# A change to a kernel

A Trainium2 kernel in raw Bass for eight cores. Each change is traced through the code before it is run; then its result is given, and at the end why.

## The inputs

From the reference program:

~~~python
kernel_name = 'mk_xattn_seq_d2_seqx_r8_c4b142'
~~~

The reference program's inputs, by name, type and shape, before any split over the cores:

~~~text
x: float32 [16, 256, 128]
ctx_768: float32 [16, 64, 96]
L0_xattn_pre_w1: float32 [96, 128]
L0_xattn_pre_w2: float32 [128, 128]
L0_xattn_norm_w: float32 [4, 128]
L0_xattn_in_proj_w: float32 [4, 512, 128]
L0_xattn_conv_w: float32 [4, 256, 4]
L0_xattn_conv_b: float32 [4, 256]
L0_xattn_x_proj_w: float32 [4, 40, 256]
L0_xattn_dt_proj_w: float32 [4, 256, 8]
L0_xattn_dt_proj_b: float32 [4, 256]
L0_xattn_A_log: float32 [4, 256, 16]
L0_xattn_D_param: float32 [4, 256]
L0_xattn_out_proj_w: float32 [4, 128, 256]
L0_xattn_final_norm_w: float32 [128]
L1_xattn_Wq1: float32 [128, 1024]
L1_xattn_Wk1: float32 [128, 1024]
L1_xattn_Wv1: float32 [128, 1024]
L1_xattn_Wo1: float32 [1024, 128]
L1_xattn_bo1: float32 [128]
L1_xattn_Wq2: float32 [128, 1024]
L1_xattn_Wk2: float32 [96, 1024]
L1_xattn_Wv2: float32 [96, 1024]
L1_xattn_Wo2: float32 [1024, 128]
L1_xattn_bo2: float32 [128]
L1_xattn_Wp: float32 [128, 1024]
L1_xattn_bp: float32 [1024]
L1_xattn_Wf: float32 [512, 128]
L1_xattn_bf: float32 [128]
L1_xattn_g1: float32 [128]
L1_xattn_b1: float32 [128]
L1_xattn_g2: float32 [128]
L1_xattn_b2: float32 [128]
L1_xattn_g3: float32 [128]
L1_xattn_b3: float32 [128]
~~~

## The kernel

This version passes the check below. Parts that the changes do not touch are left out, as marked.

~~~python
import concourse.bass as bass
# ... lines 2 to 8 stand in the diff
CORES = 8
P = 128
B = 16 // CORES
S = 256
SC = 64
T = S + SC
CD = 96
L = 4
DI = 256
NH = DI // P
NS = 16
DC = 4
DR = 8
EPS = 1e-5
# ... lines 23 to 42 stand in the diff
    with ctx:
        def sb(name, shape, dt=fp32):
# ... lines 45 to 52 stand in the diff
        cw = sb("cw", [P, L, DC, DI])
        Wxp = sb("Wxp", [P, L, NH, XPW])
        Wdt = sb("Wdt", [P, L, DI])
        Wop = sb("Wop", [P, L, NH, P])
        al = sb("al", [P, L * NH * NS])
        ch = sb("ch", [P, L, NCH])
        A = sb("A", [P, L * NH * NS])
        pre = sb("pre", [P, B * SC])
        sq = sb("sq", [P, T])
# ... lines 62 to 93 stand in the diff
        fin_x, fin_xc, fin_scaled = sem("fin_x"), sem("fin_xc"), sem("fin_scaled")
        block = ctx.enter_context(nc.Block())
        def first_needed(U):
# ... lines 97 to 102 stand in the diff
        def _(sp):
            for dst, src in ((w1[:], dram["pre_w1"]), (ctxT[:], dram["ctxT"]), (w2[:], dram["pre_w2"])):
                sp.dma_start(dst, src).then_inc(pre_in, 16)
            sp.dma_start(H[:, :, SC:T], dram["xT"]).then_inc(x_in, 16)
            for dst, src in ((ones[:], dram["ones"]), (ch[:], dram["ch"]), (al[:], dram["al"])):
                sp.dma_start(dst, src).then_inc(small_in, 16)
            def weights(l):
                for dst, src in ((ip[:, l], dram["ip"][l]), (cw[:, l], dram["cw"](l))):
                    sp.dma_start(dst, src).then_inc(front_in[l], 16)
# ... lines 112 to 137 stand in the diff
                nc.gpsimd.tensor_tensor(yg[:, h, t0:], yg[:, h, t0:], sz[:, U % 2, h, t0:],
                                        ALU.mult).then_inc(g_ready, 1)
            def times_c(U, i):
# ... lines 141 to 168 stand in the diff
            act.wait_ge(pre_mm, 1)
            nc.scalar.activation(pre[:], psP[0][:, 0:B * SC], ACT.Silu).then_inc(pre_act, 1)
            act.wait_ge(pre_mm, 2)
            nc.scalar.activation(H[:, :, 0:SC], psP[1][:, 0:B * SC].rearrange("p (b t) -> p b t", t=SC),
                                 ACT.Copy).then_inc(pre_act, 1)
            nc.scalar.preload_act_table_set("natural_log_exp_and_others")
            act.wait_ge(consts_set, 1)
            act.wait_ge(small_in, 16 * 3)
            nc.scalar.activation(A[:], al[:], ACT.Exp).then_inc(a_exp, 1)
            act.wait_ge(a_exp, 1)
            nc.scalar.activation(A[:], A[:], ACT.Copy, scale=-1.0).then_inc(a_ready, 1)
            def evac(f, q, out, func=ACT.Identity, t0=0, **kw):
                act.wait_ge(proj_done, f * NU + q + 1)
                nc.scalar.activation(out, psP[q % 2][:out.shape[0], t0:T], func, **kw).then_inc(proj_evac, 1)
            def square(f):
                if f < B:
                    act.wait_ge(x_in, 16)
                    act.wait_ge(pre_act, 2)
                else:
                    act.wait_ge(h_updated, f - B + 1)
                nc.scalar.activation(sq[:], seq(f), ACT.Square).then_inc(sq_ready, 1)
# ... lines 190 to 302 stand in the diff
                nc.vector.tensor_tensor(seq(U)[:, t0:], seq(U)[:, t0:], psP[0][:, t0:T],
# ... lines 304 to 324 stand in the diff
                nc.vector.scalar_tensor_tensor(X[:, fb], H[:, fb, SC:T], vec[:, V_FN:V_FN + 1], frs, ALU.mult,
                                               ALU.mult).then_inc(fin_x, 1)
            def fin_centre():
                dve.wait_ge(fin_sum, 2)
                nc.vector.scalar_tensor_tensor(fxc, fsum, -1.0 / P, X[:, fb], ALU.mult, ALU.add).then_inc(fin_xc, 1)
            def fin_scale():
                dve.wait_ge(fin_rs, 2)
                nc.vector.scalar_tensor_tensor(fxc, fxc, vec[:, V_G:V_G + 1], frs, ALU.mult,
                                               ALU.mult).then_inc(fin_scaled, 1)
# ... lines 334 to 364 stand in the diff
        @block.tensor
        def _(pe):
            pe.wait_ge(pre_in, 16 * 3)
            nc.tensor.matmul(psP[0][:, 0:B * SC], w1[:], ctxT[:], start=True, stop=True).then_inc(pre_mm, 1)
            pe.wait_ge(pre_act, 1)
            nc.tensor.matmul(psP[1][:, 0:B * SC], w2[:], pre[:], start=True, stop=True).then_inc(pre_mm, 1)
            pe.wait_ge(pre_act, 2)
            pe.wait_ge(consts_set, 1)
            pe.wait_ge(zero_set, 1)
            pe.wait_ge(small_in, 16 * 3)
            def use(f, q):
                if f * NU + q >= 2:
                    pe.wait_ge(proj_evac, f * NU + max(q - 1, 0))
                return psP[q % 2]
            def rms(f):
                bank = use(f, U_RMS)
                pe.wait_ge(sq_ready, f + 1)
                nc.tensor.matmul(bank[:, 0:T], ones[:], sq[:], start=True, stop=True).then_inc(proj_done, 1)
            def in_x(f, h):
                bank = use(f, U_XI + h)
                pe.wait_ge(xn_ready, f + 1)
                pe.wait_ge(folded, f // B + 1)
                for t in range(DC):
                    last = nc.tensor.matmul(bank[:, 0:T], cw[:, f // B, t, h * P:(h + 1) * P], xn[:, t:t + T],
                                            start=(t == 0), stop=(t == DC - 1))
                last.then_inc(proj_done, 1)
            def in_z(f, h):
                t0 = first_needed(f)
                bank = use(f, U_Z[h])
                nc.tensor.matmul(bank[:, t0:T], ip[:, f // B, DI + h * P:DI + (h + 1) * P], xn[:, DC - 1 + t0:],
                                 start=True, stop=True).then_inc(proj_done, 1)
            def x_proj(f):
                bank = use(f, U_XP)
                pe.wait_ge(proj_evac, f * NU + U_XI + NH)
                pe.wait_ge(proj_in[f // B], 16 * 3)
                for h in range(NH):
                    last = nc.tensor.matmul(bank[0:XPW, 0:T], Wxp[:, f // B, h, :], u[:, f % 2, h, :],
                                            start=(h == 0), stop=(h == NH - 1))
                last.then_inc(proj_done, 1)
            def dt_proj(f, h):
                bank = use(f, U_DT + h)
                pe.wait_ge(proj_evac, f * NU + U_XP + 1)
# ... lines 407 to 442 stand in the diff
                t0 = first_needed(U)
                if h == 0:
                    pe.wait_ge(proj_evac, min(U + 2, STEPS) * NU)
                    if U == STEPS - 1:
                        pe.wait_ge(h_updated, U)
                pe.wait_ge(g_ready, U * NH + h + 1)
                last = nc.tensor.matmul(psP[0][:, t0:T], Wop[:, U // B, h, :], yg[:, h, t0:],
                                        start=(h == 0), stop=(h == NH - 1))
                if h == NH - 1:
                    last.then_inc(out_done, 1)
            def fin_sums(j):
                if j == 0:
                    pe.wait_ge(proj_evac, STEPS * NU)
                if j == 1:
                    pe.wait_ge(fin_x, 1)
                else:
                    pe.wait_ge(fin_sq, 1 + j // 2)
                nc.tensor.matmul(fsum, ones[:], X[:, fb] if j == 1 else fsq, start=True, stop=True).then_inc(fin_sum, 1)
            rms(0)
            in_x(0, 0)
            in_x(0, 1)
            in_z(0, 0)
            in_z(0, 1)
# ... lines 466 to 513 stand in the diff
            out_proj(STEPS - 1, 1)
HEADS = 16
DH = 64
INNER = HEADS * DH
PAIRS = HEADS // 2
QT = S // P
FFI = 4 * P
FC = FFI // P
TOK = B * S
QSCALE = DH ** -0.5
V_FN, V_G, V_B, V_BO, V_BF, V_BP, NVEC = 0, 1, 4, 7, 9, 10, 18
NQKV = 12
RINGP = 4
HALF = PAIRS // 2
CG = 2 * QT
def attention_phase(nc, H, X, XN, eye, ones, ctxT, vec, wq, wk, wv, wo, load, ca, ff, out):
    ctx = ExitStack()
    with ctx:
        def sb(name, shape):
            return ctx.enter_context(nc.sbuf_tensor(name, shape, fp32))
        def sem(name):
            return ctx.enter_context(nc.semaphore("at_" + name))
        def bank(name):
            return ctx.enter_context(nc.psum_tensor("at_" + name, [P, BANK], fp32))
        wq2, wk2, wv2, wo2 = ca
        wp, wf = ff
        eps = sb("at_eps", [P, 1])
        hsq, hrs = sb("hsq", [P, S]), sb("hrs", [P, S])
        xc, xsq, rs = sb("xc", [P, B, S]), sb("xsq", [P, B, S]), sb("at_rs", [P, B, S])
# ... lines 543 to 548 left out
        kT, vT = sb("kT", [P, PAIRS, B * SC]), sb("vT", [P, PAIRS, B * SC])
        G = sb("G", [P, B, PAIRS, 2, SC])
        VW = sb("VW", [P, B, PAIRS, P])
        cmax = sb("cmax", [P, CG, HEADS // 2])
        csum, cinv = sb("csum", [P, CG, HEADS // 2]), sb("cinv", [P, CG, HEADS // 2])
        cp = sb("cp", [P, CG, HEADS // 2, SC])
# ... lines 555 to 557 left out
        bS, bT, bO = ([bank(f"{n}{i}") for i in range(2)] for n in "STO")
        bR, bW = bank("R"), bank("W")
        ca_in, ff_in, stored = sem("ca_in"), sem("ff_in"), sem("stored")
        eps_set, h_sq, h_sum, h_ln, h_rs, x_ready = (sem(n) for n in ("eps_set", "h_sq", "h_sum", "h_ln", "h_rs",
                                                                     "x_ready"))
        mean_sum, xc_ready, sq_ready, var_sum = (sem(n) for n in ("mean_sum", "xc_ready", "sq_ready", "var_sum"))
        ln_done, rs_ready, scaled, xn_ready = (sem(n) for n in ("ln_done", "rs_ready", "scaled", "xn_ready"))
        proj_done, q_evac, kv_evac = sem("proj_done"), sem("q_evac"), sem("kv_evac")
        s_done, max_done, exp_done = sem("s_done"), sem("max_done"), sem("exp_done")
# ... lines 567 to 574 left out
        f_done, y_done = sem("f_done"), sem("y_done")
# ... lines 576 to 586 left out
        def _(sp):
# ... lines 588 to 598 left out
        def _(pool):
            nc.gpsimd.memset(eps[:], EPS).then_inc(eps_set, 1)
            nc.gpsimd.tensor_tensor(hsq[:], H[:, 1, SC:T], H[:, 1, SC:T], ALU.mult).then_inc(h_sq, 1)
            def normalise(h):
                pool.wait_ge(rinv_done, h + 1)
                r = h % RINGP
                nc.gpsimd.tensor_tensor(pr[:, r], pr[:, r], rinv[:, :, h % HEADS:h % HEADS + 1].broadcast_to([P, QT, S]),
                                        ALU.mult).then_inc(norm_done, 1)
# ... lines 607 to 616 left out
        def _(pe):
# ... lines 618 to 620 left out
            def mean(which, b):
                if which == 0:
                    pe.wait_ge(x_ready, b)
                    dst = bT[b]
                else:
                    pe.wait_ge(wo_evac if which == 1 else co_evac, b + 1)
                    dst = bR
                nc.tensor.matmul(dst[:, 0:S], ones[:], X[:, b], start=True, stop=True).then_inc(mean_sum, 1)
            def variance(which, b):
                pe.wait_ge(sq_ready, ln(which, b) + 1)
                dst = bO[b] if which == 0 else bR
# ... lines 632 to 634 left out
            def project(b, n):
# ... lines 636 to 642 left out
                dst = proj_bank(b, n)
                if n == 0 and b > 0:
                    pe.wait_ge(xn_ready, ln(0, b) + 1)
                if n < 8:
                    w = (wq, wk)[n // 4]
                    for i in range(2):
                        c = (n % 4 * 2 + i) * P
                        last = nc.tensor.matmul(dst[:, i * S:(i + 1) * S], w[:, c:c + P], XN[:, b], start=True, stop=True)
                else:
                    t, half = (n - 8) // 2, n % 2
                    last = nc.tensor.matmul(dst[:], XN[:, b, t * P:(t + 1) * P], wv[:, half * BANK:(half + 1) * BANK],
# ... lines 654 to 759 left out
            def gate(b, two):
                if two == 0:
                    pe.wait_ge(xn_ready, ln(2, b) + 1)
                    if b == 0:
                        pe.wait_ge(ctx_act, 10)
                        pe.wait_ge(ctx_dve, 6)
                elif b > 0:
                    pe.wait_ge(co_evac, B)
                chunks(b, two, gate_bank(b, two), FFI).then_inc(g_done, 1)
# ... lines 769 to 982 left out
        def _(dve):
# ... lines 984 to 1000 left out
            def kv_out(b, n):
                dve.wait_ge(proj_done, b * NQKV + 4 + n + 1)
                if n < 4:
                    dst = k[:, b % 2, 2 * n:2 * n + 2, :].rearrange("p a s -> p (a s)")
                else:
                    dst = v[:, b % 2, (n - 4) // 2, n % 2 * BANK:(n % 2 + 1) * BANK]
                src = bW if b == 0 and n % 2 else bR
# ... lines 1008 to 1042 left out
            def sums(n):
# ... lines 1044 to 1087 left out
            sums(0)
            subtract_max(2)
            sums(1)
            residual(1, wo_done, 2, V_BO, wo_evac)
            subtract_max(3)
            sums(2)
            vw_out(0)
            centre(1, 1)
            sums(3)
# ... lines 1097 to 1103 left out
            sums(4)
            subtract_max(6)
            centre(2, 0)
            sums(5)
            subtract_max(7)
            sums(6)
            sums(7)
            scale_shift(2, 0)
            residual(1, co_half, 4, V_BO + 1, co_evac)
            centre(2, 1)
            scale_shift(2, 1)
            gated(0)
            gated(1)
            finish(0)
            finish(1)
def build(nc, ins, out):
    ctx = ExitStack()
    with ctx:
        def sb(name, shape):
            return ctx.enter_context(nc.sbuf_tensor(name, shape, fp32))
        eye = sb("eye", [P, P])
        ones = sb("ones", [P, P])
        ctxT = sb("ctxT", [CD, B * SC])
        vec = sb("vec", [P, NVEC])
        H = sb("H", [P, B, T])
        X, XN = (sb(n, [P, B, S]) for n in ("X", "XN"))
        wq1, wk1, wv1 = (sb(n, [P, INNER]) for n in ("wq1", "wk1", "wv1"))
        wo1 = sb("wo1", [P, PAIRS, P])
        later = [(vec[:], ins["vec"]), (wq1[:], ins["wq1"]), (wk1[:], ins["wk1"]), (wv1[:], ins["wv1"]),
                 (wo1[:], ins["wo1"])]
# ... lines 1134 to 1141 stand in the diff
        wp = sb("wp", [P, 2 * FFI])
        wf = sb("wf", [P, FC, P])
        load = ([(wk2[:], ins["wk2"]), (wv2[:], ins["wv2"]), (wq2[:], ins["wq2"]), (wo2[:], ins["wo2"])],
                [(wp[:], ins["wp"]), (wf[:], ins["wf"])])
# ... lines 1146 to 1166 stand in the diff
        cw=m["conv_w"].transpose(0, 2, 1),
        xp=halves(xp), op=halves(m["out_proj_w"]),
        dtw=np.concatenate([m["dt_proj_w"].transpose(0, 2, 1), m["dt_proj_b"][:, None, :]], axis=1),
        al=m["A_log"].reshape(L, NH, P, NS).transpose(2, 0, 1, 3).reshape(P, L * NH * NS),
        ch=np.concatenate([m["norm_w"][:, :, None], chan(m["conv_b"]), chan(m["D_param"])], axis=2).transpose(1, 0, 2),
        vec=np.concatenate([col(v) for v in (m["final_norm_w"], t["g1"], t["g2"], t["g3"], t["b1"], t["b2"], t["b3"],
                                             t["bo1"], t["bo2"], t["bf"], t["bp"])], axis=1),
        wq1=t["Wq1"], wk1=t["Wk1"], wv1=t["Wv1"], wo1=rows(t["Wo1"]), wq2=rows(t["Wq2"].T), wk2=t["Wk2"], wv2=t["Wv2"],
        wo2=rows(t["Wo2"]), wp=t["Wp"], wf=rows(t["Wf"]),
    )
    every = {k: np.ascontiguousarray(v) for k, v in every.items()}
    in_maps = []
    for c in range(CORES):
        own = slice(c * B, (c + 1) * B)
        arrays = dict(every, ctxT=np.ascontiguousarray(a["ctx_768"][own].reshape(B * SC, CD).T),
                      xT=np.ascontiguousarray(a["x"][own].transpose(2, 0, 1)))
        in_maps.append({f"in_{k}": v for k, v in arrays.items()})
    nc = bacc.Bacc("TRN2", target_bir_lowering=False, num_devices=1)
    ins = {k: nc.dram_tensor(f"in_{k}", v.shape, mybir.dt.from_np(v.dtype), kind="ExternalInput").ap()
           for k, v in arrays.items()}
    out = nc.dram_tensor("out_0", (P, TOK), fp32, kind="ExternalOutput").ap()
    build(nc, ins, out)
    r = run_bass_kernel_spmd(nc, in_maps, core_ids=list(range(CORES)))
    return np.ascontiguousarray(np.concatenate([r.results[c]["out_0"].reshape(P, B, S).transpose(1, 2, 0)
                                                for c in range(CORES)]))
~~~

## The check

Each version is built for the chip and then run in the instruction-level simulator with its race detector on. The run must end, and the outputs must be finite and agree with the reference within bounds. A version can fail by a data race, a semaphore race, a deadlock, NaN or inf, wrong values, a read of memory that it has not written, or a refusal by the build. The simulator fills memory that was never written with NaN and refuses most reads of bytes that still belong to an earlier tile.

## Change 1, to the kernel above

~~~diff
--- before.py
+++ after.py
@@ -2,7 +2,6 @@
 from concourse import mybir
 from contextlib import ExitStack
 fp32 = mybir.dt.float32
-bf16 = mybir.dt.bfloat16
 ALU = mybir.AluOpType
 ACT = mybir.ActivationFunctionType
 AX = mybir.AxisListType
@@ -23,20 +22,23 @@
 BANK = 512
 SIZES = [3, 3, 3, 3, 3, 1]
 NG = len(SIZES)
-PIECES = [(h, sum(SIZES[:g]), n) for h in range(NH) for g, n in enumerate(SIZES)]
+STARTS = [sum(SIZES[:g]) for g in range(NG)]
+PIECES = [(h, STARTS[g], n) for h in range(NH) for g, n in enumerate(SIZES)]
 NP = len(PIECES)
 STEPS = L * B
 RING = 6
 HRING = 8
-AHEAD = 4
-C_SLOTS = {9: (0, 1), 10: (2, 3), 11: (4, 5)}
-C_OUT = {8: (0, 1), 9: (2, 3), 10: (4, 5)}
-SUM_SLOTS = {1: (0,), 2: (1,), 5: (2,), 6: (3,), 7: (4, 5), 8: (6,), 9: (7,), 10: (8,), 11: (9,)}
+PRING = 2
+POOL_PIECES = (2, 4, 10)
+DVE_PIECES = tuple(i for i in range(NP) if i not in POOL_PIECES)
+NPOOL, NDVE = len(POOL_PIECES), len(DVE_PIECES)
+DECAYS = {0: (3,), 1: (2, 5), 2: (6,), 3: (4, 7), 4: (8, 9), 9: (10, 11), 10: (NP,), 11: (NP + 1,)}
+SUM_SLOTS = {1: (0,), 2: (1,), 4: (2,), 5: (3,), 6: (4,), 7: (5,), 9: (6,), 10: (7,), 11: (8, 9)}
 BC = 2 * NS
-XPW = 3 * BC + DR
-DTROW = 3 * BC
-U_RMS, U_XI, U_Z, U_XP, U_DT, U_C = 0, 1, (3, 4), 5, 6, 8
-NU = U_C + NG
+XPW = BC + DR
+DTROW = BC
+U_RMS, U_XI, U_Z, U_XP, U_DT = 0, 1, (3, 4), 5, 6
+NU = 8
 CH_NORM, CH_BIAS, CH_D, NCH = 0, 1, 1 + NH, 1 + 2 * NH
 def mamba_phase(nc, H, X, XN, vec, eye, ones, ctxT, dram):
     ctx = ExitStack()
@@ -45,8 +47,7 @@
             return ctx.enter_context(nc.sbuf_tensor(name, shape, dt))
         def sem(name):
             return ctx.enter_context(nc.semaphore(name))
-        sel = sb("sel", [3 * BC, BC, P], bf16)
-        eps = sb("eps", [P, 1])
+        eps, nil = sb("eps", [P, 1]), sb("nil", [P, max(SIZES), 1])
         w1 = sb("w1", [CD, P])
         w2 = sb("w2", [P, P])
         ip = sb("ip", [P, L, 2 * DI])
@@ -62,32 +63,35 @@
         rs = sb("rs", [P, T])
         xn = sb("xn", [P, T + DC - 1])
         F = sb("F", [P, T])
-        res = sb("res", [2 * BC, T])
-        part = sb("part", [3 * BC, 2, T], bf16)
         u = sb("u", [P, 2, NH, T])
         sz = sb("sz", [P, 2, NH, T])
         dt = sb("dt", [P, 2, NH, T])
         dtu = sb("dtu", [P, 2, NH, T])
+        Bb = sb("Bb", [P, NS, T])
         Cb = sb("Cb", [P, 2, NS, T])
         dA = sb("dA", [P, RING, max(SIZES), T])
+        dB = sb("dB", [P, PRING, max(SIZES), T])
         hs = sb("hs", [P, HRING, max(SIZES), T])
         yg = sb("yg", [P, NH, T])
         psB = [ctx.enter_context(nc.psum_tensor(f"psB{i}", [P, 2 * BANK], fp32)) for i in range(2)]
-        psY = [ctx.enter_context(nc.psum_tensor(f"psY{i}", [P, BANK], fp32)) for i in range(NH)]
-        psPP = ctx.enter_context(nc.psum_tensor("psP", [P, 2 * BANK], fp32))
-        psP = [psPP[:, i * BANK:(i + 1) * BANK] for i in range(2)]
-        pre_in, x_in, small_in = sem("pre_in"), sem("x_in"), sem("small_in")
+        psY = ctx.enter_context(nc.psum_tensor("psY", [P, BANK], fp32))
+        psV = ctx.enter_context(nc.psum_tensor("psV", [P, BANK], fp32))
+        psP = [ctx.enter_context(nc.psum_tensor(f"psP{i}", [P, BANK], fp32)) for i in range(2)]
+        pre_in, x_in, small_in, eye_in = sem("pre_in"), sem("x_in"), sem("small_in"), sem("eye_in")
         front_in = [sem(f"front_in{l}") for l in range(L)]
         proj_in = [sem(f"proj_in{l}") for l in range(L)]
-        sel_in, later_in = sem("sel_in"), sem("later_in")
+        later_in = sem("later_in")
+        rows_stored = sem("rows_stored")
+        b_in = [sem(f"b_in{g}") for g in range(NG)]
+        c_in = [[sem(f"c_in{par}_{g}") for g in range(NG)] for par in range(2)]
         consts_set, zero_set = sem("consts_set"), sem("zero_set")
         pre_mm, pre_act = sem("pre_mm"), sem("pre_act")
         folded, a_exp, a_ready = sem("folded"), sem("a_exp"), sem("a_ready")
         h_updated, sq_ready, rstd_ready, xn_ready = sem("h_updated"), sem("sq_ready"), sem("rstd_ready"), sem("xn_ready")
         proj_done, proj_evac = sem("proj_done"), sem("proj_evac")
-        part_written, res_ready = sem("part_written"), sem("res_ready")
-        dtu_ready = sem("dtu_ready")
-        B_ready, dbu_done, dA_ready, scan_done = sem("B_ready"), sem("dbu_done"), sem("dA_ready"), sem("scan_done")
+        dtu_ready, v_ready = sem("dtu_ready"), sem("v_ready")
+        drive_done, pdrive_done = sem("drive_done"), sem("pdrive_done")
+        dA_ready, pdA_ready, scan_done = sem("dA_ready"), sem("pdA_ready"), sem("scan_done")
         z_done, reduce_done, y_done, g_ready = sem("z_done"), sem("reduce_done"), sem("y_done"), sem("g_ready")
         out_done = sem("out_done")
         fin_sq, fin_sum, fin_ln, fin_rs = sem("fin_sq"), sem("fin_sum"), sem("fin_ln"), sem("fin_rs")
@@ -97,6 +101,12 @@
             return SC if U // B == L - 1 else 0
         def seq(U):
             return H[:, U % B, :]
+        def drives(U, i):
+            return U * NDVE + DVE_PIECES.index(i) + 1
+        def pdrives(U, i):
+            return U * NPOOL + POOL_PIECES.index(i) + 1
+        def flat(t, n):
+            return t[:, 0:n * T].rearrange("p (n t) -> p n t", t=T)
         fb = (STEPS - 2) % B
         fsq, frs, fxc, fsum = sq[:, 0:S], rs[:, 0:S], xn[:, 0:S], psP[1][:, 0:S]
         @block.sync
@@ -112,26 +122,57 @@
                 for dst, src in ((Wxp[:, l], dram["xp"][l]), (Wdt[DTROW:DTROW + DR + 1, l], dram["dtw"][l]),
                                  (Wop[:, l], dram["op"][l])):
                     sp.dma_start(dst, src).then_inc(proj_in[l], 16)
+            def spread(f):
+                t0 = first_needed(f)
+                sp.wait_ge(proj_evac, f * NU + U_XP + 1)
+                sp.dma_start(dram["bc"][f], F[0:BC, :]).then_inc(rows_stored, 16)
+                sp.wait_ge(rows_stored, 16 * (f + 1))
+                for g in range(NG):
+                    n0, n = STARTS[g], SIZES[g]
+                    if f >= 1:
+                        if NG + g in POOL_PIECES:
+                            sp.wait_ge(pdrive_done, pdrives(f - 1, NG + g))
+                        else:
+                            sp.wait_ge(drive_done, drives(f - 1, NG + g))
+                    sp.dma_start(Bb[:, n0:n0 + n, :],
+                                 dram["bc"][f:f + 1, n0:n0 + n, :].broadcast_to([P, n, T])).then_inc(b_in[g], 16)
+                    if f >= 2:
+                        sp.wait_ge(z_done, (f - 2) * NP + NG + g + 1)
+                    sp.dma_start(Cb[:, f % 2, n0:n0 + n, t0:],
+                                 dram["bc"][f:f + 1, NS + n0:NS + n0 + n, t0:].broadcast_to([P, n, T - t0])
+                                 ).then_inc(c_in[f % 2][g], 16)
             weights(0)
-            for dst, src in ((sel[:], dram["sel"]), (eye[:], dram["eye"])):
-                sp.dma_start(dst, src).then_inc(sel_in, 16)
+            sp.dma_start(eye[:], dram["eye"]).then_inc(eye_in, 16)
+            spread(0)
             for l in range(1, L):
                 weights(l)
             for dst, src in dram["later"]:
                 sp.dma_start(dst, src).then_inc(later_in, 16)
+            for f in range(1, STEPS):
+                spread(f)
             sp.wait_ge(later_in, 16 * len(dram["later"]))
         @block.gpsimd
         def _(pool):
             nc.gpsimd.memset(eps[:], EPS)
+            nc.gpsimd.memset(nil[:], 0.0)
             nc.gpsimd.memset(xn[:, 0:DC - 1], 0.0).then_inc(consts_set, 1)
-            pool.wait_ge(consts_set, 1)
-            def normalise(f):
-                pool.wait_ge(rstd_ready, f + 1)
-                nc.gpsimd.tensor_tensor(xn[:, DC - 1:], seq(f), rs[:], ALU.mult).then_inc(xn_ready, 1)
             def times_u(f, h):
                 pool.wait_ge(proj_evac, f * NU + U_DT + h + 1)
+                if f >= 2:
+                    pool.wait_ge(v_ready, (f - 2) * NH + h + 1)
                 nc.gpsimd.tensor_tensor(dtu[:, f % 2, h], dt[:, f % 2, h], u[:, f % 2, h],
                                         ALU.mult).then_inc(dtu_ready, 1)
+            def drive(U, i):
+                h, n0, n = PIECES[i]
+                k = pdrives(U, i) - 1
+                pool.wait_ge(b_in[i % NG], 16 * (U + 1))
+                pool.wait_ge(dtu_ready, U * NH + h + 1)
+                if k >= PRING:
+                    before = (k - PRING) // NPOOL * NP + POOL_PIECES[(k - PRING) % NPOOL]
+                    pool.wait_ge(scan_done, before + 1)
+                nc.gpsimd.tensor_tensor(dB[:, k % PRING, 0:n], Bb[:, n0:n0 + n, :],
+                                        dtu[:, U % 2, h:h + 1, :].broadcast_to([P, n, T]),
+                                        ALU.mult).then_inc(pdrive_done, 1)
             def gate(U, h):
                 t0 = first_needed(U)
                 pool.wait_ge(y_done, U * NH + h + 1)
@@ -141,28 +182,38 @@
                 h, n0, n = PIECES[i]
                 t0 = first_needed(U)
                 if h == 0:
-                    pool.wait_ge(proj_evac, U * NU + U_C + i + 1)
+                    pool.wait_ge(c_in[U % 2][i], 16 * (U // 2 + 1))
                 pool.wait_ge(scan_done, U * NP + i + 1)
-                nc.gpsimd.tensor_tensor(hs[:, (U * NP + i) % HRING, 0:n, t0:], hs[:, (U * NP + i) % HRING, 0:n, t0:],
-                                        Cb[:, U % 2, n0:n0 + n, t0:], ALU.mult).then_inc(z_done, 1)
-            normalise(0)
+                r = (U * NP + i) % HRING
+                nc.gpsimd.tensor_tensor(hs[:, r, 0:n, t0:], hs[:, r, 0:n, t0:], Cb[:, U % 2, n0:n0 + n, t0:],
+                                        ALU.mult).then_inc(z_done, 1)
+            def fold(l):
+                pool.wait_ge(front_in[l], 16 * 2)
+                nc.gpsimd.tensor_tensor(cw[:, l], ip[:, l, 0:DI].unsqueeze(1).broadcast_to([P, DC, DI]), cw[:, l],
+                                        ALU.mult).then_inc(folded, 1)
+            pool.wait_ge(folded, 1)
             for h in range(NH):
                 times_u(0, h)
             for U in range(STEPS):
                 f = U + 1
                 for i in range(NP):
-                    if U > 0 and i == 1:
-                        gate(U - 1, 1)
+                    if i == 0:
+                        drive(U, 2)
+                    if i == 1:
+                        if U > 0:
+                            gate(U - 1, 1)
+                        drive(U, 4)
+                    if i == 5 and U % B == 0 and U // B + 1 < L:
+                        fold(U // B + 1)
+                    if i == 8:
+                        gate(U, 0)
+                        drive(U, 10)
                     if f < STEPS:
-                        if i == 2:
-                            normalise(f)
                         if i == 9:
                             times_u(f, 0)
-                    if U > 0 and i == 4:
-                        times_u(U, 1)
+                        if i == 10:
+                            times_u(f, 1)
                     times_c(U, i)
-                    if i == 10:
-                        gate(U, 0)
             gate(STEPS - 1, 1)
         @block.scalar
         def _(act):
@@ -190,113 +241,105 @@
             def rstd(f):
                 evac(f, U_RMS, rs[:], ACT.Ln, scale=1.0 / P, bias=eps[:])
                 act.wait_ge(proj_evac, f * NU + U_RMS + 1)
-                nc.scalar.activation(rs[:], rs[:], ACT.Exp, scale=-0.5).then_inc(rstd_ready, 1)
+                nc.scalar.activation(psP[U_RMS][:, 0:T], rs[:], ACT.Exp, scale=-0.5).then_inc(rstd_ready, 1)
             def front_out(f):
                 par, l, t0 = f % 2, f // B, first_needed(f)
-                def z_out(h):
-                    evac(f, U_Z[h], sz[:, par, h, t0:], ACT.Silu, t0)
                 nc.scalar.preload_act_table_set("silu_and_others")
                 if f >= 2:
                     act.wait_ge(y_done, (f - 1) * NH)
                     act.wait_ge(g_ready, (f - 1) * NH)
                 for h in range(NH):
                     evac(f, U_XI + h, u[:, par, h, :], ACT.Silu, bias=ch[:, l, CH_BIAS + h:CH_BIAS + h + 1])
-                z_out(0)
-                z_out(1)
+                for h in range(NH):
+                    evac(f, U_Z[h], sz[:, par, h, t0:], ACT.Silu, t0)
                 nc.scalar.preload_act_table_set("softplus")
+                if f >= 1:
+                    act.wait_ge(rows_stored, 16 * f)
                 evac(f, U_XP, F[0:XPW, :])
-                act.wait_ge(proj_evac, f * NU + U_XP + 1)
-                nc.scalar.activation(part[:, par, :], F[0:3 * BC, :], ACT.Copy).then_inc(part_written, 1)
-                for h in range(NH):
-                    dt_out(f, h)
-                next_part(f, 0)
-                nc.scalar.preload_act_table_set("natural_log_exp_and_others")
-            def next_part(f, j):
-                rows = BC * (2 - j)
-                act.wait_ge(res_ready, f * 2 + j + 1)
-                nc.scalar.activation(part[0:rows, f % 2, :], res[0:rows, :], ACT.Copy).then_inc(part_written, 1)
-            def dt_out(f, h):
                 if f >= 2:
                     act.wait_ge(dtu_ready, (f - 1) * NH)
-                    act.wait_ge(dA_ready, (f - 1) * NP)
-                evac(f, U_DT + h, dt[:, f % 2, h], ACT.Softplus)
-            def c_out(f, g):
-                t0 = first_needed(f)
-                n0, n = sum(SIZES[:g]), SIZES[g]
-                act.wait_ge(proj_done, f * NU + U_C + g + 1)
-                nc.scalar.activation(Cb[:, f % 2, n0:n0 + n, t0:],
-                                     psPP[:, 0:n * (T - t0)].rearrange("p (n t) -> p n t", t=T - t0),
-                                     ACT.Copy).then_inc(proj_evac, 1)
+                    act.wait_ge(dA_ready, (f - 1) * NDVE)
+                    act.wait_ge(pdA_ready, (f - 1) * NPOOL)
+                for h in range(NH):
+                    evac(f, U_DT + h, dt[:, par, h], ACT.Softplus)
+                nc.scalar.preload_act_table_set("natural_log_exp_and_others")
+            def drive_input(U, h):
+                act.wait_ge(dtu_ready, U * NH + h + 1)
+                if U > 0 or h > 0:
+                    act.wait_ge(drive_done, drives(U, NG - 1) if h else drives(U - 1, NP - 1))
+                nc.scalar.activation(psV[:, 0:T], dtu[:, U % 2, h], ACT.Copy).then_inc(v_ready, 1)
             def decay(U, i):
                 h, n0, n = PIECES[i]
                 l = U // B
-                if U * NP + i >= RING:
-                    act.wait_ge(scan_done, U * NP + i - RING + 1)
-                if n0 == 0:
-                    act.wait_ge(proj_evac, U * NU + U_DT + h + 1)
+                act.wait_ge(proj_evac, U * NU + U_DT + h + 1)
+                if i in POOL_PIECES:
+                    act.wait_ge(scan_done, U * NP + i - 1)
+                    dst, ready = flat(psB[i % 2], n), pdA_ready
+                    nc.scalar.activation(dst[:, :, 0:1], nil[:, 0:n], ACT.Copy)
+                else:
+                    k = drives(U, i) - 1
+                    if k >= RING:
+                        before = (k - RING) // NDVE * NP + DVE_PIECES[(k - RING) % NDVE]
+                        act.wait_ge(scan_done, before + 1)
+                    dst, ready = dA[:, k % RING, 0:n], dA_ready
                 for m in range(n):
                     a = (l * NH + h) * NS + n0 + m
-                    last = nc.scalar.activation(dA[:, i % RING, m, 1:T], dt[:, U % 2, h, 1:T], ACT.Exp,
-                                                scale=A[:, a:a + 1])
-                last.then_inc(dA_ready, 1)
+                    last = nc.scalar.activation(dst[:, m, 1:T], dt[:, U % 2, h, 1:T], ACT.Exp, scale=A[:, a:a + 1])
+                last.then_inc(ready, 1)
+            def fin_square(j):
+                if j == 0:
+                    act.wait_ge(h_updated, STEPS - 1)
+                else:
+                    act.wait_ge(fin_xc, 1)
+                nc.scalar.activation(fsq, fxc if j else H[:, fb, SC:T], ACT.Square).then_inc(fin_sq, 1)
+            def fin_deviation(j):
+                act.wait_ge(fin_sum, (1, 3)[j])
+                nc.scalar.activation(frs, fsum, ACT.Ln, bias=eps[:], scale=1.0 / P).then_inc(fin_ln, 1)
+                act.wait_ge(fin_ln, j + 1)
+                nc.scalar.activation(frs, frs, ACT.Exp, scale=-0.5).then_inc(fin_rs, 1)
+            act.wait_ge(a_ready, 1)
             square(0)
             rstd(0)
             front_out(0)
-            next_part(0, 1)
-            for g in range(NG):
-                if g < AHEAD:
-                    decay(0, g)
-                c_out(0, g)
+            decay(0, 0)
+            drive_input(0, 0)
+            decay(0, 1)
             for U in range(STEPS):
                 f = U + 1
                 for i in range(NP):
-                    if f < STEPS:
-                        for g in C_OUT.get(i, ()):
-                            c_out(f, g)
-                    if i + AHEAD < NP:
-                        decay(U, i + AHEAD)
-                    elif f < STEPS:
-                        decay(f, i + AHEAD - NP)
+                    if i == 10 and f < STEPS:
+                        drive_input(f, 0)
+                    for p in DECAYS.get(i, ()):
+                        if p < NP:
+                            decay(U, p)
+                        elif f < STEPS:
+                            decay(f, p - NP)
+                        if p == 8:
+                            drive_input(U, 1)
                     if f < STEPS:
                         if i == 2:
                             square(f)
                             rstd(f)
                         if i == 4:
                             front_out(f)
-                        if i == 5:
-                            next_part(f, 1)
-            def fin_deviation(j):
-                act.wait_ge(fin_sum, (1, 3)[j])
-                nc.scalar.activation(frs, fsum, ACT.Ln, bias=eps[:], scale=1.0 / P).then_inc(fin_ln, 1)
-                act.wait_ge(fin_ln, j + 1)
-                nc.scalar.activation(frs, frs, ACT.Exp, scale=-0.5).then_inc(fin_rs, 1)
-            act.wait_ge(h_updated, STEPS - 1)
-            nc.scalar.activation(fsq, H[:, fb, SC:T], ACT.Square).then_inc(fin_sq, 1)
-            fin_deviation(0)
-            act.wait_ge(fin_xc, 1)
-            nc.scalar.activation(fsq, fxc, ACT.Square).then_inc(fin_sq, 1)
-            fin_deviation(1)
+                    elif i in (5, 8):
+                        fin_square(i // 8)
+                        fin_deviation(i // 8)
         @block.vector
         def _(dve):
-            nc.vector.memset(dA[:].rearrange("p r n t -> p (r n) t")[:, :, 0:1], 0.0)
-            nc.vector.memset(F[DTROW:P, :], 1.0).then_inc(zero_set, 1)
+            nc.vector.memset(F[DTROW:2 * DTROW, :], 1.0)
+            nc.vector.memset(dA[:].rearrange("p r n t -> p (r n) t")[:, :, 0:1], 0.0).then_inc(zero_set, 1)
             dve.wait_ge(zero_set, 1)
-            def fold(l):
-                dve.wait_ge(front_in[l], 16 * 2)
-                norm = ch[:, l, CH_NORM:CH_NORM + 1]
-                nc.vector.scalar_tensor_tensor(cw[:, l], ip[:, l, 0:DI].unsqueeze(1).broadcast_to([P, DC, DI]), norm,
-                                               cw[:, l], ALU.mult, ALU.mult)
-                nc.vector.tensor_scalar(ip[:, l, DI:2 * DI], ip[:, l, DI:2 * DI], norm, None, ALU.mult).then_inc(folded, 1)
-            def remainder(f, j):
-                rows = BC * (2 - j)
-                dve.wait_ge(part_written, f * 3 + j + 1)
-                nc.vector.tensor_tensor(res[0:rows, :], (F if j == 0 else res)[0:rows, :], part[0:rows, f % 2, :],
-                                        ALU.subtract).then_inc(res_ready, 1)
+            def normalise(f):
+                dve.wait_ge(rstd_ready, f + 1)
+                l = f // B
+                nc.vector.scalar_tensor_tensor(xn[:, DC - 1:], seq(f), ch[:, l, CH_NORM:CH_NORM + 1], psP[U_RMS][:, 0:T],
+                                               ALU.mult, ALU.mult).then_inc(xn_ready, 1)
             def skip(U, h):
                 t0, l = first_needed(U), U // B
                 dve.wait_ge(reduce_done, U * NP + (h + 1) * NG)
                 nc.vector.scalar_tensor_tensor(yg[:, h, t0:], u[:, U % 2, h, t0:], ch[:, l, CH_D + h:CH_D + h + 1],
-                                               psY[h][:, t0:T], ALU.mult, ALU.add).then_inc(y_done, 1)
+                                               psY[:, t0:T], ALU.mult, ALU.add).then_inc(y_done, 1)
             def residual(U):
                 t0 = first_needed(U)
                 dve.wait_ge(out_done, U + 1)
@@ -304,21 +347,30 @@
                                         ALU.add).then_inc(h_updated, 1)
             def drive(U, i):
                 h, n0, n = PIECES[i]
-                if n0 == 0:
-                    dve.wait_ge(dtu_ready, U * NH + h + 1)
-                dve.wait_ge(B_ready, U * NP + i + 1)
-                bank = psB[i % 2][:, 0:n * T].rearrange("p (n t) -> p n t", t=T)
-                nc.vector.tensor_tensor(bank, bank, dtu[:, U % 2, h:h + 1, :].broadcast_to([P, n, T]),
-                                        ALU.mult).then_inc(dbu_done, 1)
+                dve.wait_ge(b_in[i % NG], 16 * (U + 1))
+                dve.wait_ge(v_ready, U * NH + h + 1)
+                if U * NP + i >= 2:
+                    dve.wait_ge(scan_done, U * NP + i - 1)
+                nc.vector.tensor_tensor(flat(psB[i % 2], n), Bb[:, n0:n0 + n, :],
+                                        psV[:, 0:T].unsqueeze(1).broadcast_to([P, n, T]),
+                                        ALU.mult).then_inc(drive_done, 1)
             def scan(U, i):
                 h, n0, n = PIECES[i]
-                dve.wait_ge(dbu_done, U * NP + i + 1)
-                dve.wait_ge(dA_ready, U * NP + i + 1)
                 if U * NP + i >= HRING:
                     dve.wait_ge(reduce_done, U * NP + i - HRING + 1)
+                decays, drive = psB[i % 2][:, 0:n * T], psB[i % 2][:, 0:n * T]
+                if i in POOL_PIECES:
+                    k = pdrives(U, i) - 1
+                    dve.wait_ge(pdrive_done, k + 1)
+                    dve.wait_ge(pdA_ready, k + 1)
+                    drive = dB[:, k % PRING, 0:n].rearrange("p n t -> p (n t)")
+                else:
+                    k = drives(U, i) - 1
+                    dve.wait_ge(drive_done, k + 1)
+                    dve.wait_ge(dA_ready, k + 1)
+                    decays = dA[:, k % RING, 0:n].rearrange("p n t -> p (n t)")
                 nc.vector.tensor_tensor_scan(hs[:, (U * NP + i) % HRING, 0:n].rearrange("p n t -> p (n t)"),
-                                             dA[:, i % RING, 0:n].rearrange("p n t -> p (n t)"),
-                                             psB[i % 2][:, 0:n * T], 0.0, ALU.mult, ALU.add).then_inc(scan_done, 1)
+                                             decays, drive, 0.0, ALU.mult, ALU.add).then_inc(scan_done, 1)
             def fin_norm():
                 dve.wait_ge(later_in, 16 * len(dram["later"]))
                 dve.wait_ge(fin_rs, 1)
@@ -334,31 +386,36 @@
                 dve.wait_ge(fin_scaled, 1)
                 nc.vector.tensor_scalar(XN[:, fb], fxc, vec[:, V_B:V_B + 1], None, ALU.add)
             dve.wait_ge(small_in, 16 * 3)
-            fold(0)
-            remainder(0, 0)
-            remainder(0, 1)
+            dve.wait_ge(front_in[0], 16 * 2)
+            nc.vector.tensor_tensor(cw[:, 0], ip[:, 0, 0:DI].unsqueeze(1).broadcast_to([P, DC, DI]), cw[:, 0],
+                                    ALU.mult).then_inc(folded, 1)
+            dve.wait_ge(consts_set, 1)
+            normalise(0)
+            normalise_slot, residual_slot = 4, 2
+            drive(0, 0)
             for U in range(STEPS):
                 f = U + 1
                 for i in range(NP):
-                    if U > 0 and i == 2:
+                    if U > 0 and i == 1:
+                        skip(U - 1, 1)
+                    if f < STEPS and i == normalise_slot:
+                        normalise(f)
+                    if i + 1 < NP:
+                        if i + 1 in DVE_PIECES:
+                            drive(U, i + 1)
+                    elif f < STEPS:
+                        drive(f, 0)
+                    if U > 0 and i == residual_slot:
                         residual(U - 1)
-                    drive(U, i)
                     if f == STEPS:
+                        if i == 7:
+                            fin_norm()
                         if i == 8:
-                            fin_norm()
-                        if i == 9:
                             fin_centre()
                         if i == 11:
                             fin_scale()
-                    if U > 0 and i == 1:
-                        skip(U - 1, 1)
-                    if f < STEPS:
-                        if i in (7, 8):
-                            remainder(f, i - 7)
                     if i == 9:
                         skip(U, 0)
-                    if i == 4 and U % B == 0 and U // B + 1 < L:
-                        fold(U // B + 1)
                     scan(U, i)
             skip(STEPS - 1, 1)
             residual(STEPS - 1)
@@ -407,36 +464,14 @@
                 rows = slice(DTROW, DTROW + DR + 1)
                 nc.tensor.matmul(bank[:, 0:T], Wdt[rows, f // B, h * P:(h + 1) * P], F[rows, :],
                                  start=True, stop=True).then_inc(proj_done, 1)
-            def bcast(banks, rows, par, t0=0):
-                W = T - t0
-                for m, row in enumerate(rows):
-                    lo = m * W
-                    while lo < (m + 1) * W:
-                        hi = min((m + 1) * W, (lo // BANK + 1) * BANK)
-                        last = nc.tensor.matmul(banks[:, lo:hi], sel[:, row, :],
-                                                part[:, par, t0 + lo - m * W:t0 + hi - m * W], start=True, stop=True)
-                        lo = hi
-                return last
-            def c_bcast(f, g):
-                n0 = NS + sum(SIZES[:g])
-                pe.wait_ge(proj_evac, f * NU + U_C + g)
-                pe.wait_ge(part_written, f * 3 + 3)
-                bcast(psPP, range(n0, n0 + SIZES[g]), f % 2, first_needed(f)).then_inc(proj_done, 1)
-            def b_bcast(U, i):
-                h, n0, n = PIECES[i]
-                if U * NP + i >= 2:
-                    pe.wait_ge(scan_done, U * NP + i - 1)
-                if i == 0:
-                    pe.wait_ge(part_written, U * 3 + 3)
-                bcast(psB[i % 2], range(n0, n0 + n), U % 2).then_inc(B_ready, 1)
             def reduce(U, i):
                 h, n0, n = PIECES[i]
                 t0 = first_needed(U)
-                if n0 == 0 and U > 0:
-                    pe.wait_ge(y_done, (U - 1) * NH + h + 1)
+                if n0 == 0 and (U > 0 or h > 0):
+                    pe.wait_ge(y_done, U * NH + h)
                 pe.wait_ge(z_done, U * NP + i + 1)
                 for m in range(n):
-                    last = nc.tensor.matmul(psY[h][:, t0:T], eye[:], hs[:, (U * NP + i) % HRING, m, t0:],
+                    last = nc.tensor.matmul(psY[:, t0:T], eye[:], hs[:, (U * NP + i) % HRING, m, t0:],
                                             start=(n0 + m == 0), stop=(n0 + m == NS - 1))
                 last.then_inc(reduce_done, 1)
             def out_proj(U, h):
@@ -466,48 +501,33 @@
             x_proj(0)
             dt_proj(0, 0)
             dt_proj(0, 1)
-            pe.wait_ge(sel_in, 16 * 2)
-            b_bcast(0, 0)
-            for g in range(NG):
-                c_bcast(0, g)
+            pe.wait_ge(eye_in, 16)
             for U in range(STEPS):
                 f = U + 1
                 for i in range(NP):
-                    if i + 1 < NP:
-                        b_bcast(U, i + 1)
-                    elif f < STEPS:
-                        b_bcast(f, 0)
                     if U > 0 and i == 0:
                         reduce(U - 1, NP - 2)
                         reduce(U - 1, NP - 1)
-                    if U > 0 and i == 0:
                         out_proj(U - 1, 0)
+                    if U > 0 and i == 1:
+                        out_proj(U - 1, 1)
                     if f < STEPS:
-                        if i == 2:
+                        if i == 3:
                             rms(f)
-                        if i == 3:
+                        if i == 4:
                             in_x(f, 0)
-                        if i == 4:
                             in_x(f, 1)
-                        if i == 5:
+                        if i == 6:
                             in_z(f, 0)
                             in_z(f, 1)
                             x_proj(f)
-                        if i == 6:
+                        if i == 8:
                             dt_proj(f, 0)
                             dt_proj(f, 1)
-                    if f == STEPS and i in (7, 9, 10):
-                        fin_sums((7, 9, 10).index(i))
-                    sums = list(SUM_SLOTS.get(i, ()))
-                    for g in C_SLOTS.get(i, ()):
-                        if f < STEPS:
-                            c_bcast(f, g)
-                        if sums:
-                            reduce(U, sums.pop(0))
-                    for p in sums:
+                    if f == STEPS and i in (5, 7, 9):
+                        fin_sums((5, 7, 9).index(i))
+                    for p in SUM_SLOTS.get(i, ()):
                         reduce(U, p)
-                    if U > 0 and i == 1:
-                        out_proj(U - 1, 1)
             reduce(STEPS - 1, NP - 2)
             reduce(STEPS - 1, NP - 1)
             out_proj(STEPS - 1, 0)
@@ -1134,8 +1154,9 @@
         def taps(l):
             s = ins["cw"][l:l + 1].rearrange("a k e -> a (k e)").broadcast_to([P, DC * DI])
             return s.rearrange("p (k e) -> p k e", e=DI)
-        dram = dict({k: ins[k] for k in ("sel", "eye", "ones", "ctxT", "pre_w1", "pre_w2", "xT", "ip", "xp", "dtw",
-                                         "op", "al", "ch")}, cw=taps, later=later)
+        bc = nc.dram_tensor("bc_rows", (STEPS, 2 * NS, T), fp32).ap()
+        dram = dict({k: ins[k] for k in ("eye", "ones", "ctxT", "pre_w1", "pre_w2", "xT", "ip", "xp", "dtw",
+                                         "op", "al", "ch")}, cw=taps, later=later, bc=bc)
         mamba_phase(nc, H, X, XN, vec, eye, ones, ctxT, dram)
         wq2, wo2 = (sb(n, [P, PAIRS, P]) for n in ("wq2", "wo2"))
         wk2, wv2 = (sb(n, [CD, INNER]) for n in ("wk2", "wv2"))
@@ -1146,21 +1167,18 @@
         attention_phase(nc, H, X, XN, eye, ones, ctxT, vec, wq1, wk1, wv1, wo1, load, (wq2, wk2, wv2, wo2), (wp, wf), out)
 def kernel(**inputs):
     import numpy as np
-    import ml_dtypes
     import concourse.bacc as bacc
     from concourse.bass_utils import run_bass_kernel_spmd
     a = {k: np.asarray(v) for k, v in inputs.items()}
     m = {k[len("L0_xattn_"):]: v for k, v in a.items() if k.startswith("L0_")}
     t = {k[len("L1_xattn_"):]: v for k, v in a.items() if k.startswith("L1_")}
     xpw = m["x_proj_w"]
-    xp = np.concatenate([xpw[:, DR:]] * 3 + [xpw[:, :DR]], axis=1)
+    xp = np.concatenate([xpw[:, DR:], xpw[:, :DR]], axis=1)
     halves = lambda w: w.transpose(0, 2, 1).reshape(L, NH, P, -1).transpose(0, 2, 1, 3)
     chan = lambda v: v.reshape(L, NH, P).transpose(0, 2, 1)
     rows = lambda w: w.reshape(-1, P, P).transpose(1, 0, 2)
     col = lambda v: v.reshape(-1, P).T
     every = dict(
-        sel=np.broadcast_to((np.arange(3 * BC)[:, None] % BC == np.arange(BC))[:, :, None],
-                            (3 * BC, BC, P)).astype(ml_dtypes.bfloat16),
         ones=np.ones((P, P), np.float32), eye=np.eye(P, dtype=np.float32),
         pre_w1=m["pre_w1"], pre_w2=m["pre_w2"],
         ip=m["in_proj_w"].transpose(0, 2, 1),
~~~

### Trace

1. Hunks in order.
   - Imports: `bf16` goes.
   - Constants: `STARTS`, `PRING = 2`, `POOL_PIECES = (2, 4, 10)`, `DVE_PIECES` (nine pieces), `DECAYS`, new `SUM_SLOTS`; `XPW` is now 40, `DTROW` 32, `NU` 8.
   - Buffers: `sel`, `res`, `part` go; `nil`, `Bb`, `dB` come.
   - PSUM: one `psY`, new `psV`, `psP` split into two tensors.
   - Semaphores: `rows_stored`, `b_in`, `c_in`, `v_ready`, `drive_done`, `pdrive_done`, `pdA_ready`, `eye_in`.
   - Sync: `spread` stores F rows to DRAM and loads them back broadcast.
   - Pool: `drive`, `fold`; `normalise` leaves.
   - Scalar: rstd into `psP[0]`, `drive_input`, decays of Pool pieces in `psB`.
   - Vector: `normalise`, new `drive` and `scan`.
   - Tensor: broadcasts removed, slots moved.
   - Build and host: DRAM `bc_rows`, reordered `xp`, no `sel`.

2. Space. PSUM: `psB` takes 2 x 2 banks, `psY` 1, `psV` 1, `psP` 2, in all 8 of 8. SBUF in bytes per partition.
   - Build tensors: eye, ones, ctxT 1536; vec 72; H 2560; X and XN 4096; wq1, wk1, wv1 12288; wo1 4096. Sum 24648.
   - Mamba: eps and nil 16; w1, w2 1024; ip 8192; cw 16384; Wxp 1280; Wdt 4096; Wop 4096; al, A, pre 1536; ch 80; sq, rs, F 3840; xn 1292; u, sz, dt, dtu 20480; Bb 20480; Cb 40960; dA 23040; dB 7680; hs 30720; yg 2560. Sum 187756.
   - Total 212404. The Trainium skill gives 224 KiB less 16 KiB of descriptor scratch, about 208 KiB. About 430 bytes remain. Rounding eps, nil, vec, ch and xn up to 32 bytes adds 108, which still fits. The margin is thin but positive.

3. Row layout. `F[DTROW:2 * DTROW, :]` sets rows 32 to 63 to 1. The evacuation writes rows 0 to 39, so row 40 stays 1 for the bias. `dt_proj` takes rows 32:41 of `Wdt` and `F`, a legal start at 32 within one 32-row strip. Host `xp` puts the B and C rows at 0 to 31 and dt at 32 to 39, which agrees. Can the memset race with the evacuation? Tensor waits `zero_set` before any projection, and Scalar waits `proj_done`.

4. `spread(f)`. It waits `proj_evac, f * NU + 6`; Scalar's increments run rms, two xi, two z, xp, so 6 is the F write. The store increments `rows_stored`, and SP waits 16*(f+1) before reading DRAM back. F is rewritten only after `rows_stored, 16 * f`, so that read is covered.
   Does the Bb overwrite race with an earlier reader on the other engine? Group 2 is read by Pool piece 2 and Vector piece 8, while SP waits only `drives(f-1, 8)`. Vector's drive 8 waits `scan_done` through piece 6, and scan 2 waited `pdrive_done`; so Pool's read is finished. Group 4 is pieces 4 and 10, both Pool. All other groups are Vector twice.
   Cb: f >= 2 waits `z_done, (f - 2) * NP + NG + g + 1`, the last multiply of that group. `c_in[par][g]` reaches 16 at f=0 and 32 at f=2; `16 * (U // 2 + 1)` matches, and each increment follows the preceding wait.

5. rstd in `psP[0]`. The Ln's increment of `proj_evac` frees bank 0 before Exp writes it. Can Tensor overwrite it early? The next bank 0 writer is `in_x(f, 1)`, and `in_x(f, 0)` before it waits `xn_ready, f + 1`, which follows `normalise`. The Trainium skill states that matmuls start and complete in program order. `rms(f)` against `residual(U-1)`, which also reads bank 0: `square(f)` waits `h_updated, f - B + 1 = U`, the count after that residual. Norm is now inside xn, so dropping it from cw and ip agrees in value.

6. psV. `drive_input(U, 0)` waits `drives(U-1, 11)` and `drive_input(U, 1)` waits `drives(U, 5)`; both are Vector pieces, and Pool never reads psV. `times_u(f)` overwrites `dtu[f % 2]` after `v_ready, (f - 2) * NH + h + 1`; the other reader is Pool itself, whose `scan_done` waits in `times_c` cover scans that waited `pdrive_done`. Operands: drive reads one PSUM input (psV); scan reads one, either psB decays with dB or dA with psB; `normalise` reads one.

7. psB alternation. Bank pair 0 carries pieces 0 (drive), 2 and 4 (decay), 6 and 8 (drive), 10 (decay). A decay waits `scan_done, U * NP + i - 1`, so piece 10 follows scan 8. `drive(f, 0)` waits count 12f-1, through piece 10. The first column of a Pool decay comes from `nil`, set before `consts_set`, which Scalar waited. Columns 1..319 come from Exp. Nothing unwritten is scanned. The dA ring: in step U, piece 8 has k = 9U+6 and waits scan of piece 0; piece 0 of step f waits scan of piece 5. dB: `drive(U, 2)` waits scan of (U-1, 4), `drive(U, 4)` waits (U-1, 10), `drive(U, 10)` waits (U, 2). All right.

8. psY in one bank. `reduce(U, 0)` waits `y_done` 2U, `reduce(U, 6)` waits 2U+1. `skip(U, 0)` sits at Vector slot 9 and needs reduce 5 at Tensor slot 7; reduce 6 is at Tensor slot 9. No cycle there.

9. Deadlock, middle trip U=3, f=4. Tensor slots 0 and 1 do reduces 10, 11 and out_proj; Vector slot 1 does the skip, Pool slot 1 the gate, Vector slot 2 the residual, then Scalar slot 2 square. rms at Tensor slot 3 needs only reduce 1 before it. Vector slot 4 normalises, then drives 5, which frees Scalar's `drive_input(U, 1)` at slot 4 ahead of `front_out`. Vector slot 5 drives 6 with that value. Tensor 6 and 8 feed xp and dt; Pool slot 8 `gate(U, 0)` needs Vector slot 9, whose scans up to 8 need decays up to 8, issued by Scalar slot 4. Scalar 9 gives decay 10; Vector 10 drives 11; Scalar 10 `drive_input(f, 0)` needs `times_u(f, 0)` at Pool 9. SP's load for Vector's `drive(f, 0)` needs only drive 6 of U and old z. Layer 1's fold at U=0, slot 5 waits `front_in[1]`, which SP issues after `spread(0)`. It flows.

10. Last trip, U=7. Scalar 5 squares after `h_updated` 7; Tensor 5, 7, 9 sum; Vector 7, 8, 11 normalise, centre, scale; Scalar 8 waits `fin_xc`, and its `fin_sum` 3 comes from Tensor 9. Reuse of `xn`, `sq` and `rs` follows `in_z(7)` and `rms(7)` through Tensor order. Before the first trip, Vector's `drive(0, 0)` waits `v_ready` 1, from Scalar after `times_u(0, 0)`, which needs dt alone.

11. Weighing. No place gives a fault. The riskiest new access is the DMA over `Bb`, which two engines read; `dve.wait_ge(scan_done, U * NP + i - 1)` together with `dve.wait_ge(pdrive_done, k + 1)` closes it. The tightest resource is SBUF, with a few hundred bytes left. The forecast is that the version passes.

Verdict before the run: it passes the check (chance of passing: 84 in 100).

### Result

The version passed the check. It also gave the right result on a Trainium2 chip.

## Why change 1 passed

A near version failed with a data race:

~~~text
RaceCondition: Single-core race (core 0)
WRITE(psB1) without proper synchronization with prior op READ(psB1) which is DVE instruction #8, but this WRITE is only synchronized with DVE instructions through #6.
Prior Instruction I-1489 : DVE TensorScalarPtr wait:S[dA_ready]>=2 out=[dt.float32@hs_set+960:[[7680, 128], [1, 960]]] in=[dt.float32@dA_set+960:[[5760, 128], [1, 960]], 0, dt.float32@psB1_set:[[1024, 128], [1, 960]]] op0=AluOpType.mult reverse0=False op1=AluOpType.add reverse1=False apply_transpose=False is_tensor_scalar_addr=False is_scalar_tensor_tensor=True is_tensor_tensor_scan=True negate_second_output=False  update:S[scan_done]++1
[cut]
~~~

From that version to this one (the hunks that bear on the fault; 4 others are left out):

~~~diff
--- before.py
+++ after.py
@@ -347,4 +350,6 @@
                 dve.wait_ge(b_in[i % NG], 16 * (U + 1))
                 dve.wait_ge(v_ready, U * NH + h + 1)
+                if U * NP + i >= 2:
+                    dve.wait_ge(scan_done, U * NP + i - 1)
                 nc.vector.tensor_tensor(flat(psB[i % 2], n), Bb[:, n0:n0 + n, :],
                                         psV[:, 0:T].unsqueeze(1).broadcast_to([P, n, T]),
~~~

The near version broke at the reuse of `psB`. In the older code Tensor's `b_bcast` filled each bank pair behind `pe.wait_ge(scan_done, U * NP + i - 1)`, and Vector's `drive` waited `B_ready`. With the broadcasts gone, Vector's `drive`, which before multiplied the bank in place, is for the Vector pieces the first to write it. The line `dve.wait_ge(scan_done, U * NP + i - 1)` now orders that write after the scan two pieces back, which reads the same bank.

The near version lacks that wait; the printed hunk adds it. Its message names the read I-1489: `psB1`, element 960 of `hs` and of `dA` (slot 1 of each), `dA_ready`>=2. That is scan 1 of step 0. The printed part of the message does not name the writer; by the code above it is `drive(0, 3)`, since every Pool piece is even, so that only `drive` writes `psB1`, and 3 is the next odd piece after 1. Counting Vector instructions from 1 gives `drive(0, 1)` as #6 and scan 1 as #8, which fits "only synchronized with DVE instructions through #6". With the wait, piece 3 needs `scan_done` 2, that is scans 0 and 1.

The deciding rule comes from the message: Vector issue order alone does not clear a write after a read. The Trainium skill's measurements without a wait concern reads after writes. The near version on a chip: not run.

The trace in hindsight. The forecast was right. Step 7 decided it: its count for `drive(f, 0)` uses the wait that the near version lacked, though it spelled out only the even bank. Step 11 named the same line for `Bb`, which also holds, but did not name `psB`.

False words: step 9, "needs only reduce 1 before it": `rms` also waits `sq_ready`, and reduces 0 and 1 both precede it. Step 9, "needs only drive 6 of U and old z": `spread` first waits `proj_evac`, 8f + 6, and `rows_stored`. Step 10, "which needs dt alone": `times_u` also multiplies by `u`, and Pool waits `folded` first. Step 11, "The tightest resource is SBUF": PSUM is tighter, since step 2 itself counts all 8 of its banks as taken. None changes the outcome.

The sum 212404 recounts correctly, and the run settles the space and deadlock doubts.

To carry over. When the first write of a PSUM bank moves onto the engine that also reads it, check that the new write still waits on the semaphore of the earlier read, as the removed writer's wait did.
